# A change to a kernel

A Trainium2 kernel in Tile for eight cores. Each change is traced through the code before it is run; then its result is given, and at the end why.

## The reference

~~~python
import numpy as np
import jax
import jax.numpy as jnp
def _softmax(x, axis=-1):
    return jax.nn.softmax(x, axis=axis)
def _gelu(x):
    return jax.nn.gelu(x, approximate=True)
def _silu(x):
    return jax.nn.silu(x)
def _sigmoid(x):
    return jax.nn.sigmoid(x)
def _layernorm(x, axis=-1, eps=1e-05):
    m = jnp.mean(x, axis=axis, keepdims=True)
    v = jnp.var(x, axis=axis, keepdims=True)
    return (x - m) / jnp.sqrt(v + eps)
def _scatter_add(tgt, idx, src, axis=0):
    return tgt.at[idx].add(src)
def _segment_sum(src, seg, n):
    return jax.ops.segment_sum(src, seg, n)
kernel_name = 'mk_prb_d1_jaxref_r8_678f8f'
def setup_float32(seed: int=0):
    np.random.seed(seed)
    _w = jnp.asarray
    def _L0_attn_setup():
        import jax, jax.numpy as jnp
        import numpy as np
        B, T, H = (4, 512, 256)
        G_EPS = 0.5
        LN_EPS = 1e-05
        INIT_STD = 0.02
        def _g_log(x):
            return jnp.where(x >= 0, jnp.log(jax.nn.relu(x) + G_EPS), -jax.nn.softplus(-x))
        key = jax.random.key(0)
        ks = jax.random.split(key, 4)
        return {'hidden_states': jax.random.normal(ks[0], (B, T, H), jnp.float32), 'W_z': jax.random.normal(ks[1], (H, H), jnp.float32) * INIT_STD, 'b_z': jnp.zeros((H,), jnp.float32), 'W_h': jax.random.normal(ks[2], (H, H), jnp.float32) * INIT_STD, 'b_h': jnp.zeros((H,), jnp.float32), 'ln_w': jnp.ones((H,), jnp.float32), 'ln_b': jnp.zeros((H,), jnp.float32), 'h0': jax.random.normal(ks[3], (H,), jnp.float32) * INIT_STD}
    _L0_attn_in = _L0_attn_setup()
    def _L0_ffn_setup():
        import jax, jax.numpy as jnp
        import numpy as np
        NUM_EXPERTS = 8
        TOP_K = 2
        HIDDEN = 256
        FFN = 704
        BATCH, SEQ = (2, 128)
        key = jax.random.key(0)
        ks = jax.random.split(key, 5)
        scale = 0.02
        hidden_states = jax.random.normal(ks[0], (BATCH, SEQ, HIDDEN), dtype=jnp.float32)
        w_gate = jax.random.normal(ks[1], (NUM_EXPERTS, HIDDEN), dtype=jnp.float32) * scale
        w1 = jax.random.normal(ks[2], (NUM_EXPERTS, FFN, HIDDEN), dtype=jnp.float32) * scale
        w2 = jax.random.normal(ks[3], (NUM_EXPERTS, HIDDEN, FFN), dtype=jnp.float32) * scale
        w3 = jax.random.normal(ks[4], (NUM_EXPERTS, FFN, HIDDEN), dtype=jnp.float32) * scale
        return {'hidden_states': hidden_states, 'w_gate': w_gate, 'w1': w1, 'w2': w2, 'w3': w3}
    _L0_ffn_in = _L0_ffn_setup()
    _d = {'L0_attn_hidden_states': _L0_attn_in['hidden_states'], 'L0_attn_W_z': _L0_attn_in['W_z'], 'L0_attn_b_z': _L0_attn_in['b_z'], 'L0_attn_W_h': _L0_attn_in['W_h'], 'L0_attn_b_h': _L0_attn_in['b_h'], 'L0_attn_ln_w': _L0_attn_in['ln_w'], 'L0_attn_ln_b': _L0_attn_in['ln_b'], 'L0_attn_h0': _L0_attn_in['h0'], 'L0_ffn_w_gate': _L0_ffn_in['w_gate'], 'L0_ffn_w1': _L0_ffn_in['w1'], 'L0_ffn_w2': _L0_ffn_in['w2'], 'L0_ffn_w3': _L0_ffn_in['w3']}
    _x0 = _d['L0_attn_hidden_states']
    _d['L0_attn_hidden_states'] = jax.random.normal(jax.random.fold_in(jax.random.key(0), 1), (2, 1024, 256), dtype=_x0.dtype)
    del _x0
    return _d
def reference_float32(L0_attn_hidden_states, L0_attn_W_z, L0_attn_b_z, L0_attn_W_h, L0_attn_b_h, L0_attn_ln_w, L0_attn_ln_b, L0_attn_h0, L0_ffn_w_gate, L0_ffn_w1, L0_ffn_w2, L0_ffn_w3):
    def _L0_attn_ref(hidden_states, W_z, b_z, W_h, b_h, ln_w, ln_b, h0):
        import jax, jax.numpy as jnp
        import numpy as np
        B, T, H = (4, 512, 256)
        G_EPS = 0.5
        LN_EPS = 1e-05
        INIT_STD = 0.02
        def _g_log(x):
            return jnp.where(x >= 0, jnp.log(jax.nn.relu(x) + G_EPS), -jax.nn.softplus(-x))
        Bc, Tc, Hc = hidden_states.shape
        k = hidden_states @ W_z.T + b_z
        log_z = -jax.nn.softplus(-k)
        log_coeffs = -jax.nn.softplus(k)
        log_tilde_h = _g_log(hidden_states @ W_h.T + b_h)
        log_h0 = jnp.broadcast_to(_g_log(h0), (Bc, 1, Hc))
        log_values = jnp.concatenate([log_h0, log_z + log_tilde_h], axis=1)
        a_star = jnp.pad(jnp.cumsum(log_coeffs, axis=-1), ((0, 0), (1, 0), (0, 0)))
        log_h = a_star + jax.lax.cumlogsumexp(log_values - a_star, axis=1)
        log_h = (log_h - log_h.mean()) / jnp.std(log_h, ddof=1)
        h = jnp.exp(log_h)[:, 1:, :]
        x = h + hidden_states
        mu = x.mean(axis=-1, keepdims=True)
        var = x.var(axis=-1, keepdims=True)
        return (x - mu) * jax.lax.rsqrt(var + LN_EPS) * ln_w + ln_b
    def _L0_ffn_ref(hidden_states, w_gate, w1, w2, w3):
        import jax, jax.numpy as jnp
        import numpy as np
        NUM_EXPERTS = 8
        TOP_K = 2
        HIDDEN = 256
        FFN = 704
        BATCH, SEQ = (2, 128)
        B, S, D = hidden_states.shape
        x = hidden_states.reshape(-1, D)
        router_logits = x @ w_gate.T
        routing_weights = jax.nn.softmax(router_logits.astype(jnp.float32), axis=-1)
        routing_weights, selected_experts = jax.lax.top_k(routing_weights, TOP_K)
        routing_weights = routing_weights / jnp.sum(routing_weights, axis=-1, keepdims=True)
        routing_weights = routing_weights.astype(x.dtype)
        out = jnp.zeros_like(x)
        for e in range(NUM_EXPERTS):
            expert_weight = jnp.sum(routing_weights * (selected_experts == e), axis=-1, keepdims=True)
            h = jax.nn.silu(x @ w1[e].T) * (x @ w3[e].T)
            out = out + h @ w2[e].T * expert_weight
        return out.reshape(B, S, D)
    x = L0_attn_hidden_states
    xn = _layernorm(x, axis=-1)
    x = x + _L0_attn_ref(xn, L0_attn_W_z, L0_attn_b_z, L0_attn_W_h, L0_attn_b_h, L0_attn_ln_w, L0_attn_ln_b, L0_attn_h0) + _L0_ffn_ref(xn, L0_ffn_w_gate, L0_ffn_w1, L0_ffn_w2, L0_ffn_w3)
    return x
_drawn_inputs = setup_float32
def setup_float32(seed=0):
    import zlib
    import numpy as np
    out = dict(_drawn_inputs(seed))
    spreads = {'L0_attn_b_z': (0.0, 1.18),
     'L0_attn_b_h': (0.0, 0.939),
     'L0_attn_ln_w': (1.0, 0.2),
     'L0_attn_ln_b': (0.0, 0.389)}
    factors = {'L0_attn_h0': 64.0,
     'L0_ffn_w_gate': 6.286,
     'L0_ffn_w1': 5.52,
     'L0_ffn_w2': 5.451,
     'L0_ffn_w3': 5.452,
     'L0_attn_W_h': 6.592}
    for name, (base, spread) in spreads.items():
        noise = np.random.default_rng([zlib.crc32(name.encode()), seed]).standard_normal(out[name].shape)
        drawn = base * np.exp(spread * noise) if base else spread * noise
        out[name] = jnp.asarray(drawn.astype(out[name].dtype))
    for name, factor in factors.items():
        out[name] = (out[name] * factor).astype(out[name].dtype)
    return out
def setup_inputs():
    return {k: jnp.asarray(v).astype(jnp.bfloat16) for k, v in setup_float32(0).items()}
def reference(**inputs):
    out = reference_float32(**{k: v.astype(jnp.float32) for k, v in inputs.items()})
    return jax.tree.map(lambda v: v.astype(jnp.bfloat16), out)
~~~

## The kernel

This version passes the check below.

~~~python
import numpy as np
import concourse.bass as bass
from concourse import mybir
from concourse.replica_groups import PhysicalAddress, get_dma_mask_from_physical, logical_to_physical_core_id
from contextlib import ExitStack
G = [list(range(8))]
C = 96
NTOT = 2 * 1025 * 256
UNB = (NTOT / (NTOT - 1)) ** 0.5
BF = mybir.dt.bfloat16
F32 = mybir.dt.float32
F32R = mybir.dt.float32r
U32 = mybir.dt.uint32
A = mybir.AluOpType
AF = mybir.ActivationFunctionType
AX = mybir.AxisListType
ET = mybir.EngineType
ENGS = mybir.ALL_ENGINES
LNEXP = "natural_log_exp_and_others"
SILU = "silu_and_others"
def input_shard_spec():
    return {"L0_attn_hidden_states": (("core_a",), ("core_b", "hbm"), None)}
def kernel(tc, ins, outs):
    nc = tc.nc
    V, S, PE, GP, SY = nc.vector, nc.scalar, nc.tensor, nc.gpsimd, nc.sync
    x = ins["L0_attn_hidden_states"]
    out = outs[0]
    with ExitStack() as ctx:
        wk = ctx.enter_context(tc.sbuf_pool(name="wk", bufs=1))
        gp = ctx.enter_context(tc.sbuf_pool(name="gp", bufs=4))
        gc = ctx.enter_context(tc.sbuf_pool(name="gc", bufs=6))
        ps_l = ctx.enter_context(tc.psum_pool(name="ps_l", bufs=1))
        ps_b = ctx.enter_context(tc.psum_pool(name="ps_b", bufs=7))
        ctx.enter_context(tc.manual_schedule())
        def T(shape, dt, name):
            return wk.tile(shape, dt, name=name)
        def pb(shape, dt=F32):
            return ps_b.tile(shape, dt, name="pb")
        xt = T([128, 2, 256], BF, "xt")
        S.dma_start(out=xt[:], in_=x[0].rearrange("(n p) d -> p n d", p=128))
        S.preload_act_table_set(LNEXP)
        pid = SY.partition_id()
        w1, w2, w3 = ins["L0_ffn_w1"], ins["L0_ffn_w2"], ins["L0_ffn_w3"]
        mine = lambda w: w[bass.ds(pid, 1), :, :].rearrange("a r c -> (a r) c")
        wa = T([128, 2, 2, 704], BF, "wa")
        wb = T([128, 6, 256], BF, "wb")
        SY.dma_start_transpose(out=wa[:, :, 0, :], in_=mine(w3))
        SY.dma_start_transpose(out=wa[:, :, 1, :], in_=mine(w1))
        SY.dma_start_transpose(out=wb[:, 0:5, :], in_=mine(w2)[:, 0:640])
        w2r = T([128, 2, 64], BF, "w2r")
        SY.dma_start(out=w2r[:], in_=mine(w2)[:, 640:704].rearrange("(h p) f -> p h f", p=128))
        wg = T([128, 256], BF, "wg")
        brow = T([128, 2, 256], BF, "brow")
        epsc = T([128, 1], F32, "epsc")
        onesb = T([128, 256], BF, "onesb")
        V.memset(onesb[:], 1.0)
        V.memset(wg[:], 0.0)
        V.memset(brow[:], 0.0)
        V.memset(epsc[:], 1e-5)
        negb = T([128, 256], BF, "negb")
        V.memset(negb[:], -1.0)
        finf = [T([128, 8, 128], F32, f"fin{n}") for n in range(2)]
        fin = [f[:].bitcast(BF) for f in finf]
        V.memset(finf[0][:], 0.0)
        S.dma_start(out=wg[0:8, :], in_=ins["L0_ffn_w_gate"][:, :])
        wz = T([128, 2, 256], BF, "wz")
        wh = T([128, 2, 256], BF, "wh")
        S.dma_start(out=wz[:], in_=ins["L0_attn_W_z"][:, :].rearrange("(h p) d -> p h d", p=128))
        S.dma_start(out=brow[0:1, 0, :], in_=ins["L0_attn_b_z"][:].unsqueeze(0))
        S.dma_start(out=wh[:], in_=ins["L0_attn_W_h"][:, :].rearrange("(h p) d -> p h d", p=128))
        S.dma_start(out=brow[0:1, 1, :], in_=ins["L0_attn_b_h"][:].unsqueeze(0))
        h0 = T([128, 2], BF, "h0")
        SY.dma_start(out=h0[:], in_=ins["L0_attn_h0"][:].rearrange("(h p) -> p h", p=128))
        tab = np.full((8, 9), -1e30, np.float32)
        tab[:, 8] = 0.0
        for r in range(8):
            for q in range(8):
                if q // 4 == r // 4 and q < r:
                    tab[r, q] = 0.0
        table = nc.inline_tensor(tab, name="carry_mask")
        cmask = T([128, 9], F32, "cmask")
        SY.dma_start(out=cmask[:], in_=table[bass.ds(pid, 1), :].to_broadcast([128, 9]))
        lnw = T([128, 256], BF, "lnw")
        lnb = T([128, 256], BF, "lnb")
        SY.dma_start(out=lnw[:], in_=ins["L0_attn_ln_w"][:].unsqueeze(0).to_broadcast([128, 256]))
        SY.dma_start(out=lnb[:], in_=ins["L0_attn_ln_b"][:].unsqueeze(0).to_broadcast([128, 256]))
        onesf = T([128, 256], F32, "onesf")
        onesr = T([128, 128], F32R, "onesr")
        identr = T([128, 128], F32R, "identr")
        onesn = T([128, 128], F32, "onesn")
        ident = T([128, 128], BF, "ident")
        identf = T([128, 128], F32, "identf")
        triSf = T([128, 128], F32R, "triSf")
        triS = T([128, 128], BF, "triS")
        iot = T([128, C, 8], BF, "iot")
        iota8 = T([128, 8], F32, "iota8")
        GP.affine_select(out=ident[:], in_=onesb[:, 0:128], pattern=[[-1, 128]], compare_op=A.is_equal, fill=0.0, base=0, channel_multiplier=1)
        GP.affine_select(out=triS[:], in_=onesb[:, 0:128], pattern=[[1, 128]], compare_op=A.is_gt, fill=0.0, base=0, channel_multiplier=-1)
        GP.iota(out=iota8[:], pattern=[[1, 8]], base=0, channel_multiplier=0, allow_small_or_imprecise_dtypes=True)
        GP.iota(out=iot[:], pattern=[[1, C], [0, 8]], base=1, channel_multiplier=0, allow_small_or_imprecise_dtypes=True)
        GP.memset(onesf[:], 1.0)
        GP.affine_select(out=triSf[:], in_=onesb[:, 0:128], pattern=[[1, 128]], compare_op=A.is_gt, fill=0.0, base=0, channel_multiplier=-1)
        GP.tensor_copy(identf[:], ident[:])
        GP.tensor_copy(identr[:], ident[:])
        GP.tensor_copy(onesr[:], onesb[:, 0:128])
        GP.memset(onesn[:], UNB / NTOT)
        ntri = T([128, 256], F32R, "ntri")
        wsum = T([128, 2], F32, "wsum")
        gt = T([128, 6, 2, 4 * C], BF, "gt")
        mhalf = T([128, 1], F32, "mhalf")
        GP.memset(mhalf[:], -0.5)
        zero = T([128, 256], F32, "zero")
        GP.memset(zero[:], 0.0)
        GP.memset(gt[0:64, 5], 0.0)
        GP.memset(wb[0:64, 5, :], 0.0)
        def warm(k):
            p = pb([128, 256])
            for _ in range(k):
                PE.matmul(p[:], lhsT=onesb[:, 0:128], rhs=onesb[:], start=True, stop=True)
        warm(10)
        st = T([128, 2, 6], F32, "st")
        mv = T([128, 2, 2], F32, "mv")
        for n in range(2):
            V.bn_stats(out=st[:, n, :], in_=xt[:, n, :])
        for n in range(2):
            V.bn_aggr(out=mv[:, n, :], in_=st[:, n, :])
        rstd = T([128, 2], F32, "rstd")
        pxT = pb([128, 2, 256], BF)
        for n in range(2):
            for dk in range(2):
                PE.transpose(pxT[:, dk, n * 128 : (n + 1) * 128], xt[:, n, dk * 128 : (dk + 1) * 128], ident[:])
        xT = T([128, 2, 256], BF, "xT")
        V.tensor_copy(xT[:], pxT[:])
        S.activation(rstd[:], mv[:, :, 1], AF.Ln, bias=epsc[:])
        S.activation(rstd[:], rstd[:], AF.Exp, scale=-0.5)
        pg_ = pb([128, 2, 128], BF)
        for dk in range(2):
            PE.transpose(pg_[:, dk, :], wg[:, dk * 128 : (dk + 1) * 128], ident[:])
        warm(2)
        wgT = T([128, 2, 8], BF, "wgT")
        V.tensor_copy(wgT[:], pg_[:, :, 0:8])
        lg = pb([128, 3, 8])
        for dk in range(2):
            PE.matmul(lg[:, 2, :], lhsT=onesb[:, 0:128], rhs=wgT[:, dk, :], start=dk == 0, stop=dk == 1)
        for n in range(2):
            for dk in range(2):
                PE.matmul(lg[:, n, :], lhsT=xT[:, dk, n * 128 : (n + 1) * 128], rhs=wgT[:, dk, :], start=dk == 0, stop=dk == 1)
        gs = T([128, 8], F32, "gs")
        xn = T([128, 2, 256], BF, "xn")
        for n in range(2):
            V.tensor_scalar(out=xn[:, n, :], in0=xt[:, n, :], scalar1=mv[:, n, 0:1], scalar2=rstd[:, n : n + 1], op0=A.subtract, op1=A.mult)
        V.tensor_copy(gs[:], lg[:, 2, :])
        def transpose4(src, name):
            p = pb([128, 2, 256], BF)
            for h in range(2):
                for dk in range(2):
                    PE.transpose(p[:, dk, h * 128 : (h + 1) * 128], src[:, h, dk * 128 : (dk + 1) * 128], ident[:])
            t = T([128, 2, 256], BF, name)
            S.copy(t[:], p[:])
            return t
        wzT = transpose4(wz, "wzT")
        warm(1)
        kz = pb([128, 2, 256])
        kh = pb([128, 2, 256])
        pxt = pb([128, 2, 256], BF)
        for n in range(2):
            for dk in range(2):
                PE.transpose(pxt[:, dk, n * 128 : (n + 1) * 128], xn[:, n, dk * 128 : (dk + 1) * 128], ident[:])
        xnT = T([128, 2, 256], BF, "xnT")
        S.copy(xnT[:], pxt[:])
        whT = transpose4(wh, "whT")
        lo_ = T([128, 2, 8], F32, "logits")
        t8 = T([128, 2, 8], F32, "t8")
        ix = T([128, 2, 8], U32, "ix")
        ixf = T([128, 2, 2], F32, "ixf")
        m0 = T([128, 2, 8], F32, "m0")
        m1 = T([128, 2, 8], F32, "m1")
        mask = T([128, 2, 8], BF, "mask")
        dl = T([128, 2, 8], F32, "dl")
        for n in range(2):
            V.scalar_tensor_tensor(out=lo_[:, n, :], in0=gs[:], scalar=mv[:, n, 0:1], in1=lg[:, n, :], op0=A.mult, op1=A.subtract, reverse1=True)
        for n in range(2):
            V.max(out=t8[:, n, :], in_=lo_[:, n, :])
        for n in range(2):
            V.max_index(out=ix[:, n, :], in_max=t8[:, n, :], in_values=lo_[:, n, :])
        V.tensor_copy(ixf[:], ix[:, :, 0:2])
        i8b = iota8[:].unsqueeze(1).to_broadcast([128, 2, 8])
        V.tensor_tensor(out=m0[:], in0=i8b, in1=ixf[:, :, 0:1].to_broadcast([128, 2, 8]), op=A.is_equal)
        V.tensor_tensor(out=m1[:], in0=i8b, in1=ixf[:, :, 1:2].to_broadcast([128, 2, 8]), op=A.is_equal)
        V.tensor_tensor(out=mask[:], in0=m0[:], in1=m1[:], op=A.add)
        for n in range(2):
            V.tensor_scalar(out=dl[:, n, :], in0=lo_[:, n, :], scalar1=t8[:, n, 0:1], scalar2=rstd[:, n : n + 1], op0=A.subtract, op1=A.mult)
        ex = T([128, 2, 8], F32, "ex")
        exm = T([128, 2, 8], F32, "exm")
        den = T([128, 2], F32, "den")
        rden = T([128, 2], F32, "rden")
        wt = T([128, 2, 8], BF, "wt")
        def proj(k, wT, i, hs=(0, 1)):
            for h in hs:
                for dk in range(2):
                    PE.matmul(k[:, h, :], lhsT=wT[:, dk, h * 128 : (h + 1) * 128], rhs=xnT[:, dk, :], start=h == 0 and dk == 0, stop=False, skip_group_check=True)
                PE.matmul(k[:, h, :], lhsT=brow[:, i, h * 128 : (h + 1) * 128], rhs=onesb[:], start=False, stop=True, skip_group_check=True)
        proj(kz, wzT, 0)
        pos = pb([128, 3, 8])
        PE.matmul(pos[:, 0, :], lhsT=triS[:], rhs=mask[:, 0, :], start=True, stop=True)
        PE.matmul(pos[:, 1, :], lhsT=onesb[:, 0:128], rhs=mask[:, 0, :], start=True, stop=False)
        PE.matmul(pos[:, 1, :], lhsT=triS[:], rhs=mask[:, 1, :], start=False, stop=True)
        pm = T([128, 2, 8], BF, "pm")
        V.scalar_tensor_tensor(out=pm[:], in0=pos[:, 0:2, :], scalar=1.0, in1=mask[:], op0=A.add, op1=A.mult)
        for n in range(2):
            PE.matmul(pos[:, 2, :], lhsT=onesb[:, 0:128], rhs=mask[:, n, :], start=n == 0, stop=n == 1)
        proj(kh, whT, 1)
        Bx = pb([128, 2, 256])
        proj(Bx, wzT, 0)
        kzf = kz[:].rearrange("p h t -> p (h t)")
        khf = kh[:].rearrange("p h t -> p (h t)")
        P = T([128, 2, C, 8], BF, "P")
        def onehot(n):
            V.tensor_tensor(out=P[:, n, :, :], in0=iot[:], in1=pm[:, n, :].unsqueeze(1).to_broadcast([128, C, 8]), op=A.is_equal)
        onehot(0)
        cmax = T([128, 1], F32, "cmax")
        flag = T([128, 1], mybir.dt.int32, "flag")
        wov = T([128, 8, 2], F32, "wov")
        V.tensor_reduce(out=cmax[:], in_=pos[:, 2, :], axis=AX.X, op=A.max)
        onehot(1)
        wr = T([128, 2, 128], BF, "wr")
        xnf = T([128, 2, 256], F32, "xnf")
        for n in range(2):
            GP.tensor_scalar(out=xnf[:, n, :], in0=xt[:, n, :], scalar1=mv[:, n, 0:1], scalar2=rstd[:, n : n + 1], op0=A.subtract, op1=A.mult)
        for wi in range(2):
            GP.tensor_copy(wr[:, :, wi * 64 : wi * 64 + 64], wa[:, :, wi, 640:704])
        GP.affine_select(out=ntri[:], in_=negb[:], pattern=[[1, 256]], compare_op=A.is_ge, fill=0.0, base=0, channel_multiplier=-1)
        GP.iota(out=wsum[:], pattern=[[128, 2]], base=-256, channel_multiplier=1, allow_small_or_imprecise_dtypes=True)
        GP.memset(finf[1][:], 0.0)
        xres = T([128, 2, 256], F32R, "xres")
        GP.tensor_copy(xres[:], xt[:])
        l = T([128, 512], F32, "l")
        xm = T([128, 512], F32, "xm")
        rl = T([128, 512], F32, "rl")
        l2 = T([128, 512], F32, "l2")
        sp = T([128, 2, 256], F32R, "sp")
        S.activation(l[:], kzf, AF.Abs)
        S.activation(ex[:], dl[:], AF.Exp)
        S.activation(l[:], l[:], AF.Exp, scale=-1.0)
        S.activation(l[:], l[:], AF.Ln, bias=1.0)
        V.tensor_tensor(out=exm[:], in0=ex[:], in1=mask[:], op=A.mult)
        V.tensor_scalar(out=xm[:], in0=khf, scalar1=0.0, scalar2=None, op0=A.min)
        V.tensor_scalar(out=rl[:], in0=khf, scalar1=0.0, scalar2=None, op0=A.max)
        S.activation(l2[:], xm[:], AF.Exp)
        for h in range(2):
            S.activation(rl[:, h * 256 : h * 256 + 256], rl[:, h * 256 : h * 256 + 256], AF.Ln, bias=1.0, scale=2.0)
            S.activation(l2[:, h * 256 : h * 256 + 256], l2[:, h * 256 : h * 256 + 256], AF.Ln, bias=1.0)
        V.tensor_reduce(out=den[:], in_=exm[:], axis=AX.X, op=A.add)
        sums = T([128, 6], F32, "sums")
        for h in range(2):
            V.scalar_tensor_tensor(out=sp[:, h, :], in0=kz[:, h, :], scalar=0.0, in1=l[:, h * 256 : h * 256 + 256], op0=A.max, op1=A.add, accum_out=sums[:, h : h + 1])
        V.reciprocal(rden[:], den[:])
        V.tensor_scalar(out=flag[:], in0=cmax[:], scalar1=C + 0.5, scalar2=None, op0=A.is_gt)
        V.tensor_tensor(out=wt[:], in0=exm[:], in1=rden[:].unsqueeze(2).to_broadcast([128, 2, 8]), op=A.mult)
        xg = T([128, 8, 2, C], BF, "xg")
        rx = T([128, 8, 2, C], BF, "rx")
        pgs = {}
        for n in range(2):
            for c in range(2):
                for dk in range(2):
                    if n == 0:
                        pgs[c, dk] = pb([128, C // 2, 8])
                    PE.matmul(pgs[c, dk][:], lhsT=xn[:, n, dk * 128 : (dk + 1) * 128], rhs=P[:, n, c * (C // 2) : (c + 1) * (C // 2), :], start=n == 0, stop=n == 1)
        PE.matmul(Bx[:, 0, :], lhsT=triSf[:], rhs=sp[:, 0, :], start=False, stop=True, skip_group_check=True)
        PE.matmul(Bx[:, 1, :], lhsT=onesr[:], rhs=sp[:, 0, :], start=False, stop=False, skip_group_check=True)
        PE.matmul(Bx[:, 1, :], lhsT=triSf[:], rhs=sp[:, 1, :], start=False, stop=True, skip_group_check=True)
        for c in range(2):
            for dk in range(2):
                (S.copy if c == 1 else V.tensor_copy)(xg[:, :, dk, c * (C // 2) : (c + 1) * (C // 2)].rearrange("p e s -> p s e"), pgs[c, dk][:])
        gv = T([128, 512], F32, "gv")
        with tc.collective(replica_groups=G, shared_outs=[rx[:]], sems=1) as cc:
            GP.tensor_tensor(out=gv[:, 0:256], in0=rl[:, 0:256], in1=xm[:, 0:256], op=A.add)
            GP.tensor_tensor(out=gv[:, 0:256], in0=gv[:, 0:256], in1=l2[:, 0:256], op=A.subtract)
            GP.tensor_tensor(out=gv[:, 256:512], in0=rl[:, 256:512], in1=xm[:, 256:512], op=A.add)
            i = cc.remote_dma_broadcast_einops(rx[:], xg[:], remote_sem=cc.sems[0], rearrange="R p S k f -> S p R k f")
            cc.wait_inc(cc.sems[0], i, acquire=[rx[:]])
        V.scalar_tensor_tensor(out=wov[:].rearrange("p e n -> p n e"), in0=pm[:], scalar=C + 0.5, in1=wt[:], op0=A.is_gt, op1=A.mult)
        g0 = T([128, 4, 2], F32, "g0")
        V.tensor_scalar(out=g0[:, 0, :], in0=h0[:], scalar1=0.0, scalar2=None, op0=A.min)
        V.tensor_scalar(out=g0[:, 1, :], in0=h0[:], scalar1=0.0, scalar2=None, op0=A.max)
        S.activation(g0[:, 2, :], g0[:, 0, :], AF.Exp)
        S.activation(g0[:, 2, :], g0[:, 2, :], AF.Ln, bias=1.0)
        S.activation(g0[:, 1, :], g0[:, 1, :], AF.Ln, bias=1.0, scale=2.0)
        PT = T([C, 2, 8, 128], BF, "PT")
        Pw = T([128, 2, 8, C], BF, "Pw")
        def weigh(n):
            GP.tensor_tensor(out=Pw[:, n, :, :], in0=P[:, n, :, :].rearrange("p s e -> p e s"), in1=wt[:, n, :].unsqueeze(2).to_broadcast([128, 8, C]), op=A.mult)
        def ptrans(n, eng):
            p = K[(0, 3)[n]][0:C].bitcast(BF).rearrange("p (e t) -> p e t", e=8)
            for e in range(8):
                PE.transpose(p[:, e, :], Pw[:, n, e, :], ident[:])
            eng(PT[:, n, :, :], p)
        pw2 = pb([64, 256], BF)
        for h in range(2):
            PE.transpose(pw2[:, h * 128 : (h + 1) * 128], w2r[:, h, :], ident[:])
        S.copy(wb[64:128, 5, :], pw2[:])
        M = T([128, 2, 257], F32, "M")
        V.memset(M[:, :, 0:1], -1e30)
        dd = T([128, 2, 2, 256], F32, "dd")
        Ss = T([128, 2, 256], F32, "Ss")
        lnS = T([128, 2, 256], F32R, "lnS")
        ag = T([128, 9, 2, 2], F32, "ag")
        le = T([128, 2, 2], F32, "le")
        V.memset(ag[:, 8, :, 1], 1.0)
        GP.tensor_tensor(out=g0[:, 0, :], in0=g0[:, 0, :], in1=g0[:, 2, :], op=A.subtract)
        GP.tensor_tensor(out=g0[:, 0, :], in0=g0[:, 0, :], in1=g0[:, 1, :], op=A.add)
        GP.tensor_copy(ag[:, 8, :, 0], g0[:, 0, :])
        u = T([128, 2, 256], F32, "u")
        V.tensor_tensor(out=u[:, 0, :], in0=Bx[:, 0, :], in1=gv[:, 0:256], op=A.add)
        fn = {k: T([128, 6, 256], BF, f"fn{k}") for k in (1, 3)}
        fn2 = T([128, 2, 704], BF, "fn2")
        fT = T([128, 6, 6, 128], BF, "fT")
        fs = T([128, 2, 256], BF, "fs")
        fg = T([128, 6, 256], BF, "fg")
        fy = T([128, 256], F32, "fy")
        wsh = T([128, 7, 2], F32, "wsh")
        lhT = ps_l.tile([128, 2, 256], F32, name="lhT")
        lhf = lhT[:].rearrange("p n f -> p (n f)")
        pu = lhT
        p = lhf.bitcast(BF)[:, 0:768].rearrange("p (k f) -> p k f", k=6)
        ovf = nc.values_load(flag[0:1, 0:1], engines=ENGS, min_val=0, max_val=1)
        with tc.If(ovf > 0):
            S.preload_act_table_set(SILU)
            with tc.For_i(0, 8, 1) as e:
                for k, w in ((1, w1), (3, w3)):
                    SY.dma_start(out=fn[k][:, 0:5, :], in_=w[bass.ds(e, 1), 0:640, :].rearrange("a (j p) d -> p (a j) d", p=128))
                    SY.dma_start(out=fn[k][0:64, 5, :], in_=w[bass.ds(e, 1), 640:704, :].rearrange("a p d -> p (a d)"))
                SY.dma_start(out=fn2[:], in_=w2[bass.ds(e, 1), :, :].rearrange("a (h p) f -> p (a h) f", p=128))
                for j in range(6):
                    z = 128 if j < 5 else 64
                    f = slice(j * 128, j * 128 + z)
                    for h in range(2):
                        PE.transpose(p[:, h, 0:z], fn[1][0:z, j, h * 128 : (h + 1) * 128], ident[0:z, 0:z])
                        PE.transpose(p[:, 2 + h, 0:z], fn[3][0:z, j, h * 128 : (h + 1) * 128], ident[0:z, 0:z])
                        PE.transpose(p[0:z, 4 + h, :], fn2[:, h, f], ident[:])
                    if j < 5:
                        S.copy(fT[:, j], p)
                    else:
                        S.copy(fT[:, j, 0:4, 0:z], p[:, 0:4, 0:z])
                        S.copy(fT[0:z, j, 4:6, :], p[0:z, 4:6, :])
                    for k in range(2):
                        for dk in range(2):
                            PE.matmul(pu[0:z, k, :], lhsT=fT[:, j, 2 * k + dk, 0:z], rhs=xnT[:, dk, :], start=k == 0 and dk == 0, stop=dk == 1, skip_group_check=True)
                    S.activation(fs[0:z, 0, :], pu[0:z, 0, :], AF.Silu)
                    S.copy(fs[0:z, 1, :], pu[0:z, 1, :])
                    GP.tensor_tensor(out=fg[0:z, j, :], in0=fs[0:z, 0, :], in1=fs[0:z, 1, :], op=A.mult)
                for n in range(2):
                    for j in range(6):
                        z = 128 if j < 5 else 64
                        PE.matmul(pu[:, n, :], lhsT=fg[0:z, j, n * 128 : (n + 1) * 128], rhs=fT[0:z, j, 4:6, :], start=j == 0, stop=j == 5)
                    S.activation(fy[:], pu[:, n, :], AF.Copy, scale=wov[:, 0, n : n + 1])
                    GP.tensor_tensor(out=xres[:, n, :], in0=fy[:], in1=xres[:, n, :], op=A.add)
                GP.tensor_copy(wsh[:], wov[:, 1:8, :])
                GP.tensor_copy(wov[:, 0:7, :], wsh[:])
            S.preload_act_table_set(LNEXP)
        for n in range(2):
            PE.matmul(lhT[:, n, :], lhsT=sp[:, 0, n * 128 : (n + 1) * 128], rhs=ntri[:], start=n == 0, stop=False, skip_group_check=True)
            PE.matmul(lhT[:, n, 128:256], lhsT=sp[:, 1, n * 128 : (n + 1) * 128], rhs=ntri[:, 0:128], start=False, stop=False, skip_group_check=True)
        for h in range(2):
            if h == 1:
                V.tensor_tensor(out=u[:, 1, :], in0=Bx[:, 1, :], in1=gv[:, 256:512], op=A.add)
                V.tensor_tensor(out=u[:, 1, :], in0=u[:, 1, :], in1=l2[:, 256:512], op=A.subtract)
            V.tensor_tensor_scan(out=M[:, h, 1:257], data0=u[:, h, :], data1=u[:, h, :], initial=-1e30, op0=A.max, op1=A.max)
            GP.tensor_tensor(out=dd[:, h, 0, :], in0=M[:, h, 0:256], in1=M[:, h, 1:257], op=A.subtract)
        for h in range(2):
            V.tensor_tensor(out=dd[:, h, 1, :], in0=u[:, h, :], in1=M[:, h, 1:257], op=A.subtract)
        sg = T([128, 9, 2], F32, "sg")
        sq0 = T([128, 2], F32, "sq0")
        ys = T([128, 6, 256], BF, "ys")
        def g1o(g, j, k1, k3=None):
            o = 64 if j == 5 else 0
            p1 = K[k1][o:128, 0 : 4 * C]
            p3 = K[k3][:, 0 : 4 * C] if j < 5 else K[k1][0:64, 0 : 4 * C]
            return p1, p3, o, g, j
        def g1q(g, j, p, k):
            pp = K[k][:, 0 : 4 * C]
            for dk in range(2):
                w = wa[:, dk, 1 - p, j * 128 : (j + 1) * 128] if j < 5 else wr[:, dk, :]
                PE.matmul(pp, lhsT=w, rhs=rx[:, :, dk, 48 * g : 48 * g + 48].rearrange("p r (k s) -> p k r s", s=16), start=dk == 0, stop=dk == 1)
        def g1s(p1, p3, o, g, j):
            s1 = gp.tile([128, 4 * C], BF, name="s1")
            S.activation(s1[o:128], p1, AF.Silu)
            return s1, p3, o, g, j
        def g1m(s1, p3, o, g, j):
            V.tensor_tensor(out=gt[o:128, j, g, :], in0=s1[o:128], in1=p3, op=A.mult)
        def g1v(*a):
            g1m(*g1s(*a))
        def g1d(p1, p3, o, g, j, eng=V.tensor_copy):
            c3 = gc.tile([128, 4 * C], BF, name="c3")
            eng(c3[o:128], p3)
            return p1, c3[o:128], o, g, j
        def g2q(k0, k1):
            return [K[k0][:, 0:256], K[k1][:, 0:256], K[k1][:, 256:512]]
        def g2c(q, g, cs, first=False, last=False):
            for c in cs:
                for t in range(3):
                    PE.matmul(q[t], lhsT=gt[:, c, g, t * 128 : (t + 1) * 128], rhs=wb[:, c, :], start=first and c == cs[0] and t < 2, stop=last and c == cs[-1], skip_group_check=True)
        def alltoall(g):
            with tc.collective(replica_groups=G, shared_outs=[ry[48 * g : 48 * g + 48]], sems=1) as cc:
                i = cc.remote_dma_broadcast_einops(ry[48 * g : 48 * g + 48], ys[:, 3 * g : 3 * g + 3, :], remote_sem=cc.sems[0], rearrange="R (S a) k f -> S (k a) R f")
                cc.wait_inc(cc.sems[0], i, acquire=[ry[48 * g : 48 * g + 48]])
        ry = T([C, 8, 256], BF, "ry")
        K = [pb([128, 512]) for k in range(7)]
        for j in range(3):
            g1q(0, j, 1, j)
        for j in range(3):
            g1q(0, j, 0, 3 + j)
        g1q(0, 5, 0, 6)
        a = {j: g1o(0, j, 3 + j, j) for j in range(3)}
        a[5] = g1o(0, 5, 6)
        a[3], a[4] = g1o(0, 3, 0, 1), g1o(0, 4, 2, 3)
        for j in range(2):
            a[j] = g1d(*a[j], eng=S.copy)
        a[2] = g1d(*a[2])
        g1q(0, 3, 0, 0)
        g1q(0, 3, 1, 1)
        g1q(0, 4, 0, 2)
        for h in range(2):
            S.activation(dd[:, h, :, :], dd[:, h, :, :], AF.Exp)
        S.preload_act_table_set(SILU)
        for h in range(2):
            V.tensor_tensor_scan(out=Ss[:, h, :], data0=dd[:, h, 0, :], data1=dd[:, h, 1, :], initial=0.0, op0=A.mult, op1=A.add)
            if h == 0:
                V.tensor_copy(le[:, :, 0], M[:, :, 256])
        V.tensor_copy(le[:, :, 1], Ss[:, :, 255])
        with tc.collective(replica_groups=G, shared_outs=[ag[:, 0:8]], sems=1) as cc:
            i = cc.remote_dma_broadcast_einops(ag[:, 0:8], le[:], remote_sem=cc.sems[0], repeat="R p h f -> S p R h f")
            cc.wait_inc(cc.sems[0], i, acquire=[ag[:, 0:8]])
        V.tensor_reduce(out=sg[:, 8, 0:1], in_=g0[:, 0, :], axis=AX.X, op=A.add)
        V.tensor_tensor(out=sq0[:], in0=g0[:, 0, :], in1=g0[:, 0, :], op=A.mult)
        V.tensor_reduce(out=sg[:, 8, 1:2], in_=sq0[:], axis=AX.X, op=A.add)
        V.tensor_scalar(out=sg[:, 8, 0:1], in0=sg[:, 8, 0:1], scalar1=2.0, scalar2=None, op0=A.mult)
        V.tensor_scalar(out=sg[:, 8, 1:2], in0=sg[:, 8, 1:2], scalar1=2.0 * UNB, scalar2=None, op0=A.mult)
        V.tensor_tensor(out=sums[:, 0:2], in0=sums[:, 0:2], in1=wsum[:], op=A.mult)
        for j in range(3):
            g1v(*a[j])
        g1q(0, 4, 1, 3)
        cM = T([128, 2, 9], F32, "cM")
        mc = T([128, 2], F32, "mc")
        Sc = T([128, 2], F32, "Sc")
        Mn = T([128, 2, 256], F32R, "Mn")
        ea = T([128, 2, 256], F32, "ea")
        eb = T([128, 2, 256], F32, "eb")
        V.tensor_tensor(out=cM[:], in0=ag[:, :, :, 0].rearrange("p r h -> p h r"), in1=cmask[:].unsqueeze(1).to_broadcast([128, 2, 9]), op=A.add)
        V.tensor_reduce(out=mc[:], in_=cM[:], axis=AX.X, op=A.max)
        V.tensor_tensor(out=cM[:], in0=cM[:], in1=mc[:].unsqueeze(2).to_broadcast([128, 2, 9]), op=A.subtract)
        for h in range(2):
            V.tensor_scalar(out=Mn[:, h, :], in0=M[:, h, 1:257], scalar1=mc[:, h : h + 1], scalar2=None, op0=A.max)
            GP.tensor_tensor(out=ea[:, h, :], in0=M[:, h, 1:257], in1=Mn[:, h, :], op=A.subtract)
        weigh(0)
        for j in (5, 3):
            g1v(*a[j])
        t4 = g1s(*a[4])
        V.tensor_reduce(out=sums[:, 2:3], in_=Mn[:, 0, :], axis=AX.X, op=A.add)
        q = g2q(5, 4)
        g2c(q, 0, (0, 1, 2), first=True)
        g1q(1, 0, 1, 0)
        g1q(1, 0, 0, 2)
        g2c(q, 0, (5, 3))
        S.preload_act_table_set(LNEXP)
        sl = T([128, 2], F32, "sl")
        S.activation(cM[:], cM[:], AF.Exp)
        V.tensor_tensor(out=cM[:], in0=cM[:], in1=ag[:, :, :, 1].rearrange("p r h -> p h r"), op=A.mult)
        V.tensor_reduce(out=Sc[:], in_=cM[:], axis=AX.X, op=A.add)
        for h in range(2):
            S.activation(ea[:, h, :], ea[:, h, :], AF.Exp)
            S.activation(eb[:, h, :], Mn[:, h, :], AF.Exp, scale=-1.0, bias=mc[:, h : h + 1])
            V.tensor_tensor(out=Ss[:, h, :], in0=Ss[:, h, :], in1=ea[:, h, :], op=A.mult)
            if h == 0:
                g1m(*t4)
            V.scalar_tensor_tensor(out=Ss[:, h, :], in0=eb[:, h, :], scalar=Sc[:, h : h + 1], in1=Ss[:, h, :], op0=A.mult, op1=A.add)
        for h in range(2):
            for n in range(2):
                PE.matmul(lhT[:, n, h * 128 : (h + 1) * 128], lhsT=Mn[:, h, n * 128 : (n + 1) * 128], rhs=identr[:], start=False, stop=False, skip_group_check=True)
        g1q(1, 1, 1, 6)
        g1q(1, 1, 0, 1)
        g2c(q, 0, (4,), last=True)
        junk = T([128, 512], F32, "junk")
        V.tensor_reduce(out=sums[:, 3:4], in_=Mn[:, 1, :], axis=AX.X, op=A.add)
        for h in range(2):
            S.activation(lnS[:, h, :], Ss[:, h, :], AF.Ln, accum_out=sums[:, 4 + h : 5 + h])
            for n in range(2):
                PE.matmul(lhT[:, n, h * 128 : (h + 1) * 128], lhsT=lnS[:, h, n * 128 : (n + 1) * 128], rhs=identr[:], start=False, stop=True, skip_group_check=True)
            if h == 0:
                g1q(1, 5, 0, 3)
            if h == 0:
                S.copy(ys[:, 1:3, :], K[4][:].rearrange("p (t d) -> p t d", t=2))
            else:
                S.copy(ys[:, 0, :], q[0])
        g1q(1, 2, 1, 4)
        g1q(1, 2, 0, 5)
        S.activation(junk[:], lhf, AF.Square, scale=UNB**0.5, accum_out=sl[:, 1:2])
        S.preload_act_table_set(SILU)
        b = {0: g1o(1, 0, 2, 0), 1: g1o(1, 1, 1, 6), 5: g1o(1, 5, 3), 2: g1o(1, 2, 5, 4), 3: g1o(1, 3, 0, 6), 4: g1o(1, 4, 4, 6)}
        b[0] = g1d(*b[0])
        V.tensor_reduce(out=sl[:, 0:1], in_=sums[:], axis=AX.X, op=A.add)
        for j in (1, 2):
            b[j] = g1d(*b[j])
        g1q(1, 3, 0, 0)
        g1q(1, 3, 1, 6)
        g1q(1, 4, 0, 4)
        for j in (3, 5):
            b[j] = g1d(*b[j])
        g1q(1, 4, 1, 6)
        b[4] = g1d(*b[4])
        with tc.collective(replica_groups=G, shared_outs=[sg[:, 0:8, :]], sems=1) as cc:
            i = cc.remote_dma_broadcast_einops(sg[:, 0:8, :], sl[:], remote_sem=cc.sems[0], repeat="R p f -> S p R f")
            cc.wait_inc(cc.sems[0], i, acquire=[sg[:, 0:8, :]])
        alltoall(0)
        weigh(1)
        for j in (0, 1, 5, 2):
            g1v(*b[j])
        q = g2q(2, 1)
        g2c(q, 1, (0, 1), first=True)
        pst = K[5][:, 0:18]
        PE.matmul(pst, lhsT=onesn[:], rhs=sg[:].rearrange("p r f -> p (r f)"), start=True, stop=True)
        g2c(q, 1, (5, 2))
        mm = T([128, 2], F32, "mm")
        V.tensor_reduce(out=mm[:], in_=pst.rearrange("p (r f) -> p f r", f=2), axis=AX.X, op=A.add)
        g1v(*b[3])
        vv = T([128, 2], F32, "vv")
        V.scalar_tensor_tensor(out=vv[:, 0:1], in0=mm[:, 0:1], scalar=mm[:, 0:1], in1=mm[:, 1:2], op0=A.mult, op1=A.subtract, reverse1=True)
        GP.tensor_tensor(out=vv[:, 0:1], in0=vv[:, 0:1], in1=mhalf[:], op=A.pow)
        g1v(*b[4])
        V.scalar_tensor_tensor(out=vv[:, 1:2], in0=mm[:, 0:1], scalar=-1.0 / UNB, in1=vv[:, 0:1], op0=A.mult, op1=A.mult)
        S.preload_act_table_set(LNEXP)
        g2c(q, 1, (3, 4), last=True)
        hs = T([128, 2, 256], F32, "hs")
        st2 = T([128, 2, 6], F32, "st2")
        mv2 = T([128, 2, 2], F32, "mv2")
        rs2 = T([128, 2], F32, "rs2")
        S.activation(hs[:, 0, :], lhT[:, 0, :], AF.Exp, bias=vv[:, 1:2], scale=vv[:, 0:1])
        V.tensor_copy(ys[:, 3, :], q[0])
        S.copy(ys[:, 4:6, :], K[1][:].rearrange("p (t d) -> p t d", t=2))
        V.tensor_tensor(out=hs[:, 0, :], in0=hs[:, 0, :], in1=xnf[:, 0, :], op=A.add)
        S.activation(hs[:, 1, :], lhT[:, 1, :], AF.Exp, bias=vv[:, 1:2], scale=vv[:, 0:1])
        ptrans(0, S.copy)
        ptrans(1, S.copy)
        pf = [K[k][:, 0:256] for k in (5, 4)]
        for n in range(2):
            PE.matmul(pf[n], lhsT=identr[:], rhs=xres[:, n, :], start=True, stop=False)
            PE.matmul(pf[n], lhsT=ident[:], rhs=lnb[:], start=False, stop=False)
        alltoall(1)
        V.tensor_tensor(out=hs[:, 1, :], in0=hs[:, 1, :], in1=xnf[:, 1, :], op=A.add)
        def rstd2():
            S.activation(rs2[:], mv2[:, :, 1], AF.Ln, bias=epsc[:])
            S.activation(rs2[:], rs2[:], AF.Exp, scale=-0.5)
        ob = T([128, 2, 256], BF, "ob")
        for n in range(2):
            V.bn_stats(out=st2[:, n, :], in_=hs[:, n, :])
        for n in range(2):
            V.bn_aggr(out=mv2[:, n, :], in_=st2[:, n, :])
        rstd2()
        for n in range(2):
            V.scalar_tensor_tensor(out=hs[:, n, :], in0=hs[:, n, :], scalar=mv2[:, n, 0:1], in1=lnw[:], op0=A.subtract, op1=A.mult)
        for m in range(2):
            for e in range(8):
                PE.matmul(pf[m], lhsT=PT[:, m, e, :], rhs=ry[:, e, :], start=False, stop=e == 7)
        for m in range(2):
            V.scalar_tensor_tensor(out=ob[:, m, :], in0=hs[:, m, :], scalar=rs2[:, m : m + 1], in1=pf[m], op0=A.mult, op1=A.add)
        ov = out[:, :, :].rearrange("b t d -> (b t) d").rearrange("(r n p) d -> p r n d", n=2, p=128)
        with tc.collective(replica_groups=G, shared_outs=fin, sems=2) as cc:
            for arm in tc.SwitchCoreId([ET.Pool]):
                first = arm.logical - arm.logical % 8
                phys = [logical_to_physical_core_id(first + r, arm.node_id_4) for r in range(8)]
                masks = [get_dma_mask_from_physical(p, phys[0]) for p in phys]
                rank = arm.logical % 8
                if rank == 0:
                    cc.wait_entry_barrier(synchronizes=fin)
                    for n in range(2):
                        cc.wait_inc(cc.sems[n], sum(m.bit_count() for m in masks[1:]), acquire=[fin[n]])
                else:
                    pa = PhysicalAddress.from_phys(phys[0], node_id=arm.node_id_4)
                    for n in range(2):
                        cc.remote_dma(fin[n][:, rank, :], ob[:, n, :], remote_sem=cc.sems[n], pid=pa.pnc, routing_id=pa.rid, dma_engine_mask=masks[rank])
        for n in range(2):
            SY.dma_start(out=ov[:, 0, n, :], in_=ob[:, n, :])
        for k in range(4):
            n, w = k // 2, slice((k % 2) * 64, (k % 2) * 64 + 64)
            (S if k % 2 else SY).dma_start(out=ov[w, 1:8, n, :], in_=fin[n][w, 1:8, :])
~~~

## The check

Each version is built for the chip and then run in the instruction-level simulator with its race detector on. The run must end, and the outputs must be finite and agree with the reference within bounds. A version can fail by a data race, a semaphore race, a deadlock, NaN or inf, wrong values, a read of memory that it has not written, or a refusal by the build. The simulator fills memory that was never written with NaN and refuses most reads of bytes that still belong to an earlier tile. Tile gives a tile its slot at its first write; tiles of one tag take their slots in the order in which the code first writes them, while other ready work may be reordered; a deadlock over slots is found when the kernel is built.

## Change 1, to the kernel above

~~~diff
--- before.py
+++ after.py
@@ -488,44 +488,44 @@
                 PE.matmul(lhT[:, n, h * 128 : (h + 1) * 128], lhsT=lnS[:, h, n * 128 : (n + 1) * 128], rhs=identr[:], start=False, stop=True, skip_group_check=True)
             if h == 0:
                 g1q(1, 5, 0, 3)
+                g1q(1, 2, 1, 4)
             if h == 0:
                 S.copy(ys[:, 1:3, :], K[4][:].rearrange("p (t d) -> p t d", t=2))
             else:
                 S.copy(ys[:, 0, :], q[0])
-        g1q(1, 2, 1, 4)
         g1q(1, 2, 0, 5)
         S.activation(junk[:], lhf, AF.Square, scale=UNB**0.5, accum_out=sl[:, 1:2])
         S.preload_act_table_set(SILU)
         b = {0: g1o(1, 0, 2, 0), 1: g1o(1, 1, 1, 6), 5: g1o(1, 5, 3), 2: g1o(1, 2, 5, 4), 3: g1o(1, 3, 0, 6), 4: g1o(1, 4, 4, 6)}
         b[0] = g1d(*b[0])
         V.tensor_reduce(out=sl[:, 0:1], in_=sums[:], axis=AX.X, op=A.add)
-        for j in (1, 2):
+        for j in (1, 2, 5):
             b[j] = g1d(*b[j])
         g1q(1, 3, 0, 0)
         g1q(1, 3, 1, 6)
+        b[3] = g1d(*b[3])
         g1q(1, 4, 0, 4)
-        for j in (3, 5):
-            b[j] = g1d(*b[j])
         g1q(1, 4, 1, 6)
-        b[4] = g1d(*b[4])
         with tc.collective(replica_groups=G, shared_outs=[sg[:, 0:8, :]], sems=1) as cc:
             i = cc.remote_dma_broadcast_einops(sg[:, 0:8, :], sl[:], remote_sem=cc.sems[0], repeat="R p f -> S p R f")
             cc.wait_inc(cc.sems[0], i, acquire=[sg[:, 0:8, :]])
         alltoall(0)
         weigh(1)
-        for j in (0, 1, 5, 2):
+        q = g2q(2, 1)
+        for j in (0, 1, 5):
             g1v(*b[j])
-        q = g2q(2, 1)
         g2c(q, 1, (0, 1), first=True)
-        pst = K[5][:, 0:18]
+        pst = K[3][:, 0:18]
         PE.matmul(pst, lhsT=onesn[:], rhs=sg[:].rearrange("p r f -> p (r f)"), start=True, stop=True)
-        g2c(q, 1, (5, 2))
+        g2c(q, 1, (5,))
         mm = T([128, 2], F32, "mm")
         V.tensor_reduce(out=mm[:], in_=pst.rearrange("p (r f) -> p f r", f=2), axis=AX.X, op=A.add)
-        g1v(*b[3])
+        g1v(*b[2])
+        g2c(q, 1, (2,))
         vv = T([128, 2], F32, "vv")
         V.scalar_tensor_tensor(out=vv[:, 0:1], in0=mm[:, 0:1], scalar=mm[:, 0:1], in1=mm[:, 1:2], op0=A.mult, op1=A.subtract, reverse1=True)
         GP.tensor_tensor(out=vv[:, 0:1], in0=vv[:, 0:1], in1=mhalf[:], op=A.pow)
+        g1v(*b[3])
         g1v(*b[4])
         V.scalar_tensor_tensor(out=vv[:, 1:2], in0=mm[:, 0:1], scalar=-1.0 / UNB, in1=vv[:, 0:1], op0=A.mult, op1=A.mult)
         S.preload_act_table_set(LNEXP)
@@ -534,11 +534,10 @@
         st2 = T([128, 2, 6], F32, "st2")
         mv2 = T([128, 2, 2], F32, "mv2")
         rs2 = T([128, 2], F32, "rs2")
-        S.activation(hs[:, 0, :], lhT[:, 0, :], AF.Exp, bias=vv[:, 1:2], scale=vv[:, 0:1])
+        for n in range(2):
+            S.activation(hs[:, n, :], lhT[:, n, :], AF.Exp, bias=vv[:, 1:2], scale=vv[:, 0:1])
         V.tensor_copy(ys[:, 3, :], q[0])
-        S.copy(ys[:, 4:6, :], K[1][:].rearrange("p (t d) -> p t d", t=2))
-        V.tensor_tensor(out=hs[:, 0, :], in0=hs[:, 0, :], in1=xnf[:, 0, :], op=A.add)
-        S.activation(hs[:, 1, :], lhT[:, 1, :], AF.Exp, bias=vv[:, 1:2], scale=vv[:, 0:1])
+        V.tensor_copy(ys[:, 4:6, :], K[1][:].rearrange("p (t d) -> p t d", t=2))
         ptrans(0, S.copy)
         ptrans(1, S.copy)
         pf = [K[k][:, 0:256] for k in (5, 4)]
@@ -546,7 +545,8 @@
             PE.matmul(pf[n], lhsT=identr[:], rhs=xres[:, n, :], start=True, stop=False)
             PE.matmul(pf[n], lhsT=ident[:], rhs=lnb[:], start=False, stop=False)
         alltoall(1)
-        V.tensor_tensor(out=hs[:, 1, :], in0=hs[:, 1, :], in1=xnf[:, 1, :], op=A.add)
+        for n in range(2):
+            V.tensor_tensor(out=hs[:, n, :], in0=hs[:, n, :], in1=xnf[:, n, :], op=A.add)
         def rstd2():
             S.activation(rs2[:], mv2[:, :, 1], AF.Ln, bias=epsc[:])
             S.activation(rs2[:], rs2[:], AF.Exp, scale=-0.5)
~~~

### Trace

1. The diff, in order.
 - Hunk 1a: `g1q(1, 2, 1, 4)` moves from after the `for h` loop of `lnS` into that loop at h == 0. It lands before `S.copy(ys[:, 1:3, :], K[4][:]...)` and touches PSUM tile K[4].
 - Hunk 1b: the `g1d` copies of group 1 are reordered to 0, 1, 2, 5, then 3. The copy of b[4] is dropped (tag `c3`, 6 slots).
 - Hunk 1c: `q = g2q(2, 1)` moves up. `pst` moves from K[5] to K[3]. Chunk 2 goes after the `mm` reduce, and b[3] after the `pow`.
 - Hunk 2: both `hs` Exp activations run together, the copy of `ys[:, 4:6, :]` goes from ScalarE to VectorE, and the `hs[:, 0]` add moves later.
 - Hunk 3: both `hs` adds come after `alltoall(1)`.

2. K[4], before the change. `q = g2q(5, 4)` gives q[0] = K[5][:, 0:256], q[1] = K[4][:, 0:256] and q[2] = K[4][:, 256:512]. Group 0 accumulates there through chunks 0, 1, 2, then 5, 3, then 4 with `g2c(q, 0, (4,), last=True)`. The result leaves by `S.copy(ys[:, 1:3, :], K[4]...)` at h == 0 and `S.copy(ys[:, 0, :], q[0])` at h == 1. Only after the loop did `g1q(1, 2, 1, 4)` reuse K[4].

3. K[4], after the change. Is the group 0 result out before the bank is reused? At h == 0 the code order is: Ln activation, two lhT matmuls, `g1q(1, 5, 0, 3)`, `g1q(1, 2, 1, 4)`, then the S.copy of K[4]. In `g1q(g=1, j=2, p=1, k=4)`, `pp = K[4][:, 0:384]`. It issues two matmuls with lhsT `wa[:, dk, 0, 256:384]` (w3) and rhs `rx` slots 48..95. The dk == 0 matmul has `start=True`. By the Trainium skill's page on PSUM, a `first_mm` matmul overwrites its output elements, so columns 0..383 lose the group 0 sums and get the w3 projection of group 1.

4. Could the copy still read the old data? Tile derives dependencies from code order: the copy is written after these matmuls and reads the same tile, so it is a read after write and waits for them. No copy of K[4] stands between `g2c(q, 0, (4,), last=True)` and the new position. No second tile stands behind K[4] either; `K = [pb([128, 512]) for k in range(7)]` is made once. The copy therefore reads overwritten data on every schedule.

5. Effect. ys[:, 1, :] gets K[4][:, 0:256], all of it w3 projections. ys[:, 2, 0:128] gets columns 256..383, also projections. ys[:, 2, 128:256] keeps the true columns 384..511. `alltoall(0)` sends ys[:, 0:3], so it lands in `ry[0:48]` on all ranks. `PE.matmul(pf[m], lhsT=PT[:, m, e, :], rhs=ry[:, e, :], ...)` mixes it into the output. With w3 scaled to about 0.11 and 256 inputs of unit spread, a projection has size about 1.7. The true expert outputs sum 704 products with weights near 0.11 and are also of order one or more. The two are unrelated (hidden features against model features), so the errors are of order one on routed tokens. That is far more than rounding.

6. Is anything non-finite? K[4] holds finite matmul results of `rx` and `wa`, both fully written. The overwritten bank was written, so it is no unwritten read. The data stays finite.

7. K[4] later: b[2] = `g1o(1, 2, 5, 4)` has p3 = K[4]. The S.copy only reads, so b[2]'s `g1d` still finds the right w3 values. It precedes `g1q(1, 4, 0, 4)`.

8. K[6]: b[1]'s p3 is copied before `g1q(1, 3, 1, 6)`. b[3]'s p3 is copied before `g1q(1, 4, 1, 6)`. b[4] now reads K[6] directly in `V.tensor_tensor(out=gt..., in0=s1, in1=p3)`. That is one PSUM input with the other in SBUF, which is legal for VectorE, and no later line writes K[6]. K[0] of b[0] is copied before `g1q(1, 3, 0, 0)`.

9. K[3]: b[5] holds both halves there. Its p3 (partitions 0..63) is copied by `g1d`, and its p1 (64..127) is read by Silu in the loop `for j in (0, 1, 5)`, which is now before the `pst` matmul. The `mm` reduce reads K[3][:, 0:18] before `ptrans(1, ...)` writes K[3]. K[5] keeps b[2]'s p1 until `g1v(*b[2])`, since `pst` no longer takes K[5], and `pf` comes later. These hold.

10. K[2] and K[1]: `g2q` only forms views, so its move writes nothing. b[0] and b[1] have their Silu reads of K[2] and K[1] before `g2c(q, 1, (0, 1), first=True)`. Chunks run (0, 1), (5), (2), (3, 4), each once, with `last` on 4. Each chunk's `gt` is written before its use.

11. Slots: `c3` is allocated three times in group 0 and five times in group 1, eight in all against six slots. The seventh (j = 5) takes the slot of a[0], whose `g1v` ran earlier; the eighth takes that of a[1]. No cycle forms. `s1` is consumed at once by its multiply.

12. Hunks 2 and 3: b[4]'s Silu precedes `S.preload_act_table_set(LNEXP)`, and both Exps follow it. The V copy of K[1] (fp32 PSUM to bf16 SBUF) is legal and stands before `alltoall(1)`. Both `hs` adds precede `bn_stats`. No wait is removed.

13. Weighing: the only fault found is the moved `g1q(1, 2, 1, 4)`, which destroys K[4] before it is copied to ys[:, 1:3]. It is ordered, so it is no race; it is finite and certain on every schedule. The bank reassignments elsewhere hold. The forecast is wrong values.

Verdict before the run: it gives wrong values (chance of passing: 3 in 100).

### Result

The version gave wrong values.

~~~text
AssertionError: relative error 5.759547e-01 > 2e-2
assert 0.5759546712078599 < 0.02
~~~

## Trying a fix

Steps 3 to 5 found this fault: the relative error 5.759547e-01 against 2e-2 fits `g1q(1, 2, 1, 4)` overwriting K[4] before its copy to `ys[:, 1:3, :]`. The repair must put that copy first and keep the projection inside the h == 0 pass.

~~~diff
--- before.py
+++ after.py
@@ -489,7 +489,7 @@
             if h == 0:
                 g1q(1, 5, 0, 3)
-                g1q(1, 2, 1, 4)
             if h == 0:
                 S.copy(ys[:, 1:3, :], K[4][:].rearrange("p (t d) -> p t d", t=2))
+                g1q(1, 2, 1, 4)
             else:
                 S.copy(ys[:, 0, :], q[0])
~~~

The copy now reads the finished group 0 sums, and the matmuls of `g1q(1, 2, 1, 4)` wait for that read. ScalarE can reach the copy without those matmuls, since it needs only `g2c(q, 0, (4,), last=True)`, so no cycle forms. The moves of `pst`, `c3` and K[6] hold by steps 8 to 11. The remaining risk is a second wrong value that the first one hid, which looks small. Chance of passing: 95 in 100.

The patched version passed the check.

The run confirms that the copy before `g1q(1, 2, 1, 4)` mends the values in the simulator; the patched version was not run on a chip. It cures the fault and keeps the call in the h == 0 pass. The two matmuls now wait for the copy. That wait adds no new dependence for the h == 1 lhT matmuls queued behind them: they read `lnS[:, 1, :]`, which ScalarE computes after the copy in either version. The copy could equally stand above `g1q(1, 5, 0, 3)`.

## Why change 1 failed

The Trainium skill's page on PSUM gives the deciding rule: a `first_mm` matmul overwrites its output elements. Tile orders the accesses as the code writes them, so it keeps a wrong order too. Before the change, the same call stood after the whole `lnS` loop, behind the copy. A chip would be harmed as well, because the order is enforced and the overwrite is the instruction's stated behaviour.

The trace in hindsight. Steps 3 and 4 decided it, and they hold. Step 5 counts the damage rightly: 384 of 512 columns lost, 256 of them in `ys[:, 1, :]` and 128 in `ys[:, 2, :]`. Its projection size of about 1.7 recounts as 0.02 × 5.452 × 16 = 1.74.

One side remark is false: step 11 says that `s1` is consumed at once by its multiply, but `t4 = g1s(*a[4])` holds its `s1` tile until `g1m(*t4)` in the later `for h` loop. No other `s1` tile is made between the two, so the slots still suffice and the verdict does not turn on it.

The patched version keeps every other edit of change 1, so its pass bears out steps 7 to 12 together in the simulator (K[6] read directly, `pst` in K[3], eight `c3` tiles in six slots, the `hs` order). No run tested one of those edits alone.

To carry over. When a write, such as a matmul with `start=True`, is moved earlier onto a tile that is reused by hand, check that every read that needs the bytes it replaces still stands before it in the code; Tile keeps the written order and so will faithfully preserve a wrong one.
